# A change to a kernel

A Trainium2 kernel in raw Bass. Each change is traced through the code before it is run; then its result is given, and at the end why.

## The inputs

From the reference program:

~~~python
kernel_name = 'mk_gnn_resnorm_d1_gnn_r8_9aa351'
~~~

The reference program's inputs, by name, type and shape:

~~~text
x: float32 [4096, 512]
src: int32 [131072]
dst: int32 [131072]
edge_attr_8: float32 [131072, 8]
L0_gnn_Wq: float32 [512, 512]
L0_gnn_bq: float32 [512]
L0_gnn_Wk: float32 [512, 512]
L0_gnn_bk: float32 [512]
L0_gnn_Wv: float32 [512, 512]
L0_gnn_bv: float32 [512]
L0_gnn_Wo: float32 [512, 512]
L0_gnn_bo: float32 [512]
L0_gnn_ln1_g: float32 [512]
L0_gnn_ln1_b: float32 [512]
L0_gnn_ln2_g: float32 [512]
L0_gnn_ln2_b: float32 [512]
L0_gnn_W1: float32 [512, 1024]
L0_gnn_b1: float32 [1024]
L0_gnn_W2: float32 [1024, 512]
L0_gnn_b2: float32 [512]
~~~

## The kernel

This version passes the check below. Parts that the changes do not touch are left out, as marked.

~~~python
from contextlib import ExitStack
import concourse.bass as bass
from concourse import mybir
F32 = mybir.dt.float32
BF16 = mybir.dt.bfloat16
I32 = mybir.dt.int32
I16 = mybir.dt.int16
ALU = mybir.AluOpType
ACT = mybir.ActivationFunctionType
AX = mybir.AxisListType
P = 128
HEADS = 8
GROUP = 8
SUB = GROUP // 2
STREAMS = 8
SIDE = STREAMS // 2
REC = 12
LO = 64
EPS = 1e-5
PAIRS = GROUP // 2
PEEL = 5
RING = 3
FRONT = PEEL * GROUP
PAD_BIAS = -3.0e38
FLOOR = -1.0e38
TINY = 1.0e-30
HBUF = 4
RESET_AT = 240
SEED = float(0x5F3759DF - (1 << 31))
WHOLE = 12582912.0
NO_COL = 1 << 20
def layer_kernel(nc, x, src, dst, edge_bias, Wq, bq, Wk, bk, Wv, bv, Wo, bo, ln1_g, ln1_b,
                 ln2_g, ln2_b, W1, b1, W2, b2, out):
    L, C = x.shape
    E = src.shape[0]
    HID = W1.shape[1]
    D = C // HEADS
    NT = L // P
    KT = C // P
    HT = HID // P
    HI = L // LO
    COLS = E // P
    STEPS = COLS // STREAMS
    SPI = STEPS // NT
    TB = COLS // P
    RPP = L // P
    NAREA = (E // GROUP + 6 * L) // PEEL
    NBLK = NAREA * PEEL
    SH = SUB * HEADS
    FOLD = P // SH
    PADN = 80
    SCALE = float(D) ** -0.5
# ... lines 53 to 56 left out
    srcT = nc.dram_tensor("srcT", [COLS, P], I16, kind="Internal").ap()
    hiT = nc.dram_tensor("hiT", [COLS, P], I16, kind="Internal").ap()
    records = nc.dram_tensor("records", [NBLK * GROUP, REC], F32, kind="Internal").ap()
    row_info = nc.dram_tensor("row_info", [L, 4], F32, kind="Internal").ap()
    row_key = nc.dram_tensor("row_key", [L], F32, kind="Internal").ap()
    bias_rows = nc.dram_tensor("bias_rows", [3, 3 * C], BF16, kind="Internal").ap()
    q_rows = nc.dram_tensor("q_rows", [L, C], F32, kind="Internal").ap()
    x_rows = nc.dram_tensor("x_rows", [L, 2 * C], F32, kind="Internal").ap()
    kv = nc.dram_tensor("kv", [L, 2 * C], F32, kind="Internal").ap()
    blocks = records.rearrange("(n g) r -> n (g r)", g=GROUP)
    areas = records.rearrange("(n g) r -> n (g r)", g=FRONT)
    with ExitStack() as ctx:
        def sb(name, shape, dt=F32):
            return ctx.enter_context(nc.sbuf_tensor(name, shape, dt))
        def sem(name):
            return ctx.enter_context(nc.semaphore(name))
        HALF = GROUP * 2 * C
        region_a = sb("region_a", [P, RING * HALF])
        KV = [region_a[:, r * HALF:(r + 1) * HALF].rearrange("p (s c) -> p s c", s=GROUP) for r in range(RING)]
        pos_a = [0]
        def early(words):
            v = region_a[:, pos_a[0]:pos_a[0] + words]
            pos_a[0] += words
            return v
# ... lines 81 to 97 left out
        REGION_C = 17536
        region_c = sb("region_c", [P, REGION_C])
        pos_c = [0]
        def part(words):
            v = region_c[:, pos_c[0]:pos_c[0] + words]
            pos_c[0] += words
            return v
# ... lines 105 to 125 left out
        info_w = part(4 * LO)[0:HI, :].rearrange("h (l w) -> h l w", w=4)
        iota_f = part(P)
        key_col = part(RPP)
        rank_f, rank_t, rank_p = part(1), part(1), part(1)
# ... lines 130 to 135 left out
        pos_c[0] = 0
        row_q = part(2 * C)
        rec_all = part(4 * FRONT * REC).rearrange("p (s r) -> p s r", r=REC)
        x_w = part(2 * C)
        turned_in, turned_out = part(C), part(C)
        att, z2n = turned_in, turned_in
        attT, z2T = turned_out, part(C)
        s_all, z2 = part(2 * C), part(C)
        hT = part(HID)
        prods = part(GROUP * C).rearrange("p (s c) -> p s c", s=GROUP)
        vw = part(GROUP * C).rearrange("p (s c) -> p s c", s=GROUP)
        scT_sb, vT_sb = part(2 * P), part(C)
        assert max(used_sort, pos_c[0]) <= REGION_C
        pos_i = [sb(f"pos_i{i}", [P, STREAMS], I32) for i in range(2)]
        part_i = sb("part_i", [P, 1], I32)
        part_f = sb("part_f", [P, 1])
        side_i = sb("side_i", [P, 1], I32)
        side_f = sb("side_f", [P, 1])
        ones_bf = sb("ones_bf", [3, P], BF16)
        ident = sb("ident", [P, P])
        fold = sb("fold", [P, SH])
        quarter_f = sb("quarter_f", [P, 1])
        quarter_i = sb("quarter_i", [P, 1], I32)
        eps_t = sb("eps_t", [P, 1])
        offs = sb("offs", [HI, 1])
        ng_f = sb("ng_f", [NT, 1])
        ng_i = sb("ng_i", [NT, 1], I32)
        counts = sb("counts", [1, NT + 1], I32)[:, :]
        ln1_cols = sb("ln1_cols", [P, 2, KT])
        ln2_cols = sb("ln2_cols", [P, 2, KT])
        b1_col = sb("b1_col", [P, HT])
        b1_half = sb("b1_half", [P, HT])
        stats = sb("stats", [P, 6])
        mv = sb("mv", [P, 4])
        var_w = sb("var_w", [P, 1])
        root = sb("root", [P, 1])
        root_t = sb("root_t", [P, 1])
        std = sb("std", [P, 1])
        rstd = sb("rstd", [P, 2])
        row_all = sb("row_all", [P, NT, 4])
        row_w = sb("row_w", [P, 4])
        row_l = sb("row_l", [P, 4])
        row_x = sb("row_x", [P, 1], I32)
        page = sb("page", [P, 1])
        past = sb("past", [P, 1])
        area_i = sb("area_i", [P, 1], I32)
        cols = [sb(f"cols{r}", [P, GROUP], I32) for r in range(RING)]
        out_idx = sb("out_idx", [P, 1], I32)
        sc = sb("sc", [P, GROUP + 1, HEADS])
        pr = sb("pr", [P, GROUP + 2, HEADS])
        m_run = sb("m_run", [P, HEADS])
        l_run = sb("l_run", [P, HEADS])
        l_inv = sb("l_inv", [P, HEADS])
        singles = [ctx.enter_context(nc.psum_tensor(f"bank{i}", [P, 512], F32)) for i in range(4)]
        wide_ps = [ctx.enter_context(nc.psum_tensor(f"wide{b}", [P, 2, 512], F32)) for b in range(2)]
        bank = [singles[0], wide_ps[1][:, 0, :], singles[1], singles[2], singles[3], wide_ps[0][:, 0, :], wide_ps[0][:, 1, :], wide_ps[1][:, 1, :]]
        hist_ps = bank[3][0:HI, :]
        count_ps = bank[0][:, 0:SIDE * LO]
        turn_ps = bank[2]
        rows_ps = bank[0][:, SIDE * LO:SIDE * LO + NT * 4]
        qkv_ps = [bank[3], bank[4], bank[3]]
        scT_ps, sc_ps = bank[0][:, 0:2 * P], bank[0][:, 2 * P:2 * P + 2 * SH]
        vT_ps, acc_ps = bank[1], bank[7]
        wo_ps, q_ps = turn_ps, bank[3]
        h_ps = bank[5:7]
        y_ps, pv_ps = h_ps[0], bank[4][:, 0:(GROUP - 4) * HEADS].rearrange("p (s h) -> p s h", h=HEADS)
        names = """kv00 kv01 kv02 kv03 kv10 kv11 kv12 kv13 kv20 kv21 kv22 kv23 more_loaded rec_loaded src_loaded edges_loaded weights_loaded consts_a pad_ready
            table_cleared bias_cut bias_out bias_in hist_in hist_turned keys_ready turned turned_sb turned_out onehots_free onehots_ready hist_done prefix_in
            prefix_out info_ready info_out keys_loaded srcb0 srcb1 srcb_used hit_ready g_done sel_free oh1_ready
            counted1 table_ready pos_ready rec_ready scat0 scat1 x_loaded stats1 std1 z1_ready z1_turned z1_sb x_out
            qkv_done qkv_sb qkv_out place_ready placed rows_ready ng_turned ng_ready ng_out phase1_dve phase1_act
            phase1_pe weights2 q_loaded xb_ready xb_loaded cols_ready cols_free row_ready prods_a prods_b scT_ready
            scT_sb_ready sc_summed sc_ready p_ready v_pair0 v_pair1 v_pair2 v_pair3 summed0 summed1 summed2 summed3 landed0 landed1 landed2 landed3 vT_sb_ready acc_ready acc_taken
            att_ready att_turned
            att_sb wo_done z2_ready z2_turned z2_sb h_done0 h_done1 h_act0 h_act1 h_ready0 h_ready1 y_done y_taken out_ready out_sent consts_c
            s_ready quiet restarted pool_held dve_held sp_held""".split()
        S = {n: sem(n) for n in names}
        SRCB = [S["srcb0"], S["srcb1"]]
        SCAT = [S["scat0"], S["scat1"]]
        DMA_COUNTS = [S[f"kv{r}{pair}"] for r in range(RING) for pair in range(PAIRS)] + [S["more_loaded"]]
        H_ACT, H_READY = [S["h_act0"], S["h_act1"]], [S["h_ready0"], S["h_ready1"]]
        H_DONE = [S["h_done0"], S["h_done1"]]
        LANDED = [S[f"landed{pair}"] for pair in range(PAIRS)]
        V_READY = [S[f"v_pair{pair}"] for pair in range(PAIRS)]
        SUMMED = [S[f"summed{pair}"] for pair in range(PAIRS)]
        PRODS = [S["prods_a"], S["prods_b"]]
        KVS = [[S[f"kv{h}{pair}"] for pair in range(PAIRS)] for h in range(RING)]
        block = ctx.enter_context(nc.Block())
        def load_count(eng, t):
            return eng.value_load(counts[0:1, bass.ds(t, 1)], min_val=3, max_val=NBLK)
        def count_after(eng, t):
            return load_count(eng, eng.snap(nc.s_assert_within(t + 1, 1, NT, skip_runtime_bounds_check_because="t is a tile")))
        def tiles(eng):
            if eng.engine == mybir.EngineType.PE:
                return nc.Fori(0, NT, engines=[eng.engine], hint_back_edge=True)
            return nc.Fori(0, NT, engines=[eng.engine], head_slot={eng.engine: 0})
        def further(eng, n, body):
            with eng.If(n > 3):
                with nc.Fori(3, n, engines=[eng.engine], head_slot={eng.engine: 0} if eng.engine == mybir.EngineType.PE else None) as i:
                    body(i)
            eng.nop()
        @block.sync
        def _(sp):
# ... lines 239 to 249 left out
            for to, b in ((bo_all, bo), (b2_all, b2)):
                sp.dma_start(to, b.rearrange("(a n) -> a n", a=1).broadcast_to([P, C])).then_inc(S["weights_loaded"], 16)
            with nc.allow_non_contiguous_dma(reason="vectors of a few KB to columns"):
                for to, (g, b) in ((ln1_cols, (ln1_g, ln1_b)), (ln2_cols, (ln2_g, ln2_b))):
                    sp.dma_start(to[:, 0, :], g.rearrange("(k p) -> p k", p=P)).then_inc(S["weights_loaded"], 16)
                    sp.dma_start(to[:, 1, :], b.rearrange("(k p) -> p k", p=P)).then_inc(S["weights_loaded"], 16)
                sp.dma_start(b1_col[:, :], b1.rearrange("(k p) -> p k", p=P)).then_inc(S["weights_loaded"], 16)
            sp.wait_ge(S["turned_sb"], 2)
            for to, of in ((srcT, qx_row), (hiT, kv_row)):
                sp.dma_start(to.rearrange("(b c) e -> c b e", c=P),
                             of.bitcast(I16)[:, 0:COLS].rearrange("p (b e) -> p b e", b=TB)).then_inc(S["turned_out"], 16)
            sp.wait_ge(S["info_ready"], 1)
            sp.dma_start(row_info.rearrange("(h l) w -> h (l w)", h=HI),
# ... lines 263 to 277 left out
            def load_chunks(st, b):
                sp.wait_ge(S["srcb_used"], st + 1)
                sp.dma_start(srcb[b], chunk[bass.ds(st, 1), :].broadcast_to([P, STREAMS * P])).then_inc(SRCB[b], 16)
                for side in range(2):
                    of = slice(side * SIDE * P, (side + 1) * SIDE * P)
                    sp.dma_start(hib[b][side * HI:(side + 1) * HI, :], chunk_hi[bass.ds(st, 1), of].broadcast_to([HI, SIDE * P])).then_inc(SRCB[b], 16)
            sp.dma_start(x_in, x[0:P, :]).then_inc(S["x_loaded"], 16)
            for b in range(2):
# ... lines 286 to 316 left out
            def arrived(r):
# ... lines 318 to 327 left out
                for pair in range(PAIRS):
                    sp.wait_ge(KVS[r][pair], sp.snap(need))
                    sp.sem_inc(LANDED[pair], 1)
                sp.sem_inc(S["cols_free"], 1)
# ... lines 332 to 346 left out
        def _(pool):
            def hold(semaphore, value):
                pool.wait_ge(semaphore, value)
                pool.sem_inc(S["pool_held"], 1)
            pool.iota(iota_i[:, :], pattern=[[1, P]], base=0, channel_multiplier=0).then_inc(S["consts_a"], 1)
            pool.iota(part_i[:, :], pattern=[[0, 1]], base=0, channel_multiplier=1).then_inc(S["consts_a"], 1)
            pool.iota(rid_i[:, :], pattern=[[1, LO]], base=0, channel_multiplier=LO).then_inc(S["consts_a"], 1)
            pool.memset(pad_rec[:, :, 0:HEADS], PAD_BIAS).then_inc(S["pad_ready"], 1)
            pool.memset(pad_rec[:, :, HEADS:HEADS + 1].bitcast(I32), NO_COL).then_inc(S["pad_ready"], 1)
            pool.memset(pad_rec[:, :, HEADS + 1:REC], 0.0).then_inc(S["pad_ready"], 1)
            pool.memset(rec_w[0][:, :, HEADS + 1:REC], 0.0).then_inc(S["consts_c"], 1)
            pool.memset(rec_w[1][:, :, HEADS + 1:REC], 0.0).then_inc(S["consts_c"], 1)
            pool.memset(region_a[:, used_early:], 0.0).then_inc(S["consts_c"], 1)
            pool.wait_ge(S["consts_c"], 3)
# ... lines 361 to 382 left out
            pool.reg_mov(now, 1)
            def take_rows(to, of):
                pool.tensor_copy(to, of).then_inc(S["row_ready"], 1)
                pool.reg_add(n_row, n_row, 1)
                hold(S["row_ready"], pool.snap(n_row))
            def load_tile(u):
                pool.indirect_dma_start(rec_all[:, u * FRONT:(u + 1) * FRONT, :].rearrange("p s r -> p (s r)"), None, areas,
                                        bass.IndirectOffsetOnAxis(ap=row_w[:, 1:2].bitcast(I32), axis=0)).then_inc(S["rec_loaded"], 16)
                pool.indirect_dma_start(row_q[:, u * C:(u + 1) * C], None, q_rows,
                                        bass.IndirectOffsetOnAxis(ap=row_w[:, 0:1].bitcast(I32), axis=0)).then_inc(S["q_loaded"], 16)
            def load_x(u):
                take_rows(row_x[:, :], tile_row(u)[:, 0:1])
                pool.indirect_dma_start(x_w, None, x_rows, bass.IndirectOffsetOnAxis(ap=row_x[:, 0:1], axis=0)).then_inc(S["xb_loaded"], 16)
            def send(u):
                pool.indirect_dma_start(out, bass.IndirectOffsetOnAxis(ap=out_idx[:, 0:1], axis=0), s_all[:, u * C:(u + 1) * C], None).then_inc(S["out_sent"], 16)
            def tile_row(u):
                return row_all[:, u, :].rearrange("p a w -> p (a w)").bitcast(I32)
            def late_page(t):
                take_rows(row_l[:, :].bitcast(I32), tile_row(bass.ds(t, 1)))
                with pool.If(pool.snap(pages) > 0):
                    pool.tensor_scalar(page[:, :], page[:, :], 1.0, None, ALU.add).then_inc(S["row_ready"], 1)
                with pool.Else():
                    pool.memset(page[:, :], 1.0).then_inc(S["row_ready"], 1)
# ... lines 406 to 410 left out
                hold(S["row_ready"], pool.snap(n_row))
                pool.tensor_scalar(area_i[:, :], row_l[:, 1:2].bitcast(I32), page[:, 0:1], past[:, 0:1], ALU.add, ALU.max).then_inc(S["row_ready"], 1)
                pool.reg_add(n_row, n_row, 1)
                hold(S["row_ready"], pool.snap(n_row))
                pool.reg_add(n_late, n_late, 1)
                def load(at):
                    pool.indirect_dma_start(rec_all[:, at * FRONT:(at + 1) * FRONT, :].rearrange("p s r -> p (s r)"), None, areas,
                                            bass.IndirectOffsetOnAxis(ap=area_i[:, 0:1], axis=0)).then_inc(S["more_loaded"], 16)
# ... lines 419 to 426 left out
            def reset():
                with pool.If(pool.snap(since) >= RESET_AT):
                    pool.reg_add(n_resets, n_resets, 1)
                    hold(S["quiet"], pool.snap(n_resets))
                    pool.drain()
                    pool.dma_reset(range(DMA_COUNTS[0].num, DMA_COUNTS[-1].num + 1))
                    pool.sem_clear(range(DMA_COUNTS[0].num, DMA_COUNTS[-1].num + 1))
                    pool.reg_mov(n_late, 0)
                    pool.reg_mov(since, 0)
                    pool.drain().then_inc(S["restarted"], 1)
                pool.reg_add(since, since, 1)
            def take_cols(r, of):
                pool.tensor_copy(cols[r][:, :], rec_all[:, bass.ds(pool.snap(of, min_val=0, max_val=4 * FRONT - GROUP), GROUP), HEADS].bitcast(I32)
                                 ).then_inc(S["cols_ready"], 1)
# ... lines 441 to 461 left out
            def tail_rows(t):
                with pool.If(t > 3):
                    pool.reg_add(n_sent, n_sent, 1)
                    hold(S["out_ready"], pool.snap(n_sent))
                    with pool.If(pool.snap(side) > 0):
                        send(1)
                    with pool.Else():
                        send(0)
                pool.nop()
            def tail_input(t):
                with pool.If(t > 1):
                    pool.reg_add(n_x, n_x, 1)
                    hold(S["s_ready"], pool.snap(n_x))
                    load_x(bass.ds(pool.snap(nc.s_assert_within(t - 2, 0, NT - 3, skip_runtime_bounds_check_because="the If has t > 1")), 1))
                pool.nop()
            def next_tile(t):
                with pool.If(t < NT - 1):
                    hold(S["q_loaded"], t * 16 + 16)
                    coming = pool.snap(nc.s_assert_within(t + 1, 1, NT - 1, skip_runtime_bounds_check_because="the If has t < NT - 1"))
                    take_rows(row_w[:, :].bitcast(I32), tile_row(bass.ds(coming, 1)))
                    with pool.If(pool.snap(side) > 0):
                        load_tile(0)
                    with pool.Else():
                        load_tile(1)
                    pool.reg_mov(count, load_count(pool, coming))
                pool.nop()
# ... lines 488 to 530 left out
        def _(act):
# ... lines 532 to 541 left out
            with tiles(act) as it:
                def table(j):
                    st = it * SPI + j
                    act.wait_ge(S["counted1"], st + 1)
                    act.wait_ge(S["g_done"], st)
                    act.copy(table_sb, count_ps).then_inc(S["table_ready"], 1)
                def fill(j):
                    st = it * SPI + j
                    act.wait_ge(SCAT[j % 2], (it * (SPI // 2) + j // 2) * 16 * STREAMS)
                    act.copy(rec_w[j % 2][:, :, 0:HEADS],
                             edge_sb[:, bass.ds(st * (STREAMS * HEADS), STREAMS * HEADS)].rearrange("p (s h) -> p s h", s=STREAMS)
                             )
                    act.copy(rec_w[j % 2][:, :, HEADS:HEADS + 1].rearrange("p s o -> p (s o)").bitcast(I32),
                             dst_i[:, bass.ds(st * STREAMS, STREAMS)]).then_inc(S["rec_ready"], 1)
                act.wait_ge(S["stats1"], it + 1)
                act.activation(std[:, :], mv[:, 1:2], ACT.Sqrt, bias=eps_t[:, :]).then_inc(S["std1"], 1)
                table(0)
                fill(0)
# ... lines 560 to 565 left out
                def keep(w):
                    act.wait_ge(S["qkv_done"], it * 3 + w + 1)
                    act.activation(rows[w], qkv_ps[w][:, :], ACT.Copy, scale=SCALE if w == 0 else 1.0).then_inc(S["qkv_sb"], 1)
                for j in range(1, SPI):
                    table(j)
# ... lines 571 to 590 left out
            def take_scT():
                act.wait_ge(S["scT_ready"], now)
                act.wait_ge(S["sc_summed"], groups)
                act.copy(scT_sb, scT_ps).then_inc(S["scT_sb_ready"], 1)
            def take_vT():
                act.wait_ge(SUMMED[3], now)
                act.wait_ge(S["acc_ready"], groups)
                act.copy(vT_sb, vT_ps[:, :]).then_inc(S["vT_sb_ready"], 1)
            def exponents():
                act.wait_ge(S["sc_ready"], now)
                act.activation(pv_ps, sc[:, 3:GROUP - 1, :], ACT.Exp)
                act.activation(pr[:, 0:GROUP + 1, :], sc[:, :, :], ACT.Exp).then_inc(S["p_ready"], 1)
                act.drain()
            def weigh(pair, reg, freed, t=None, first=False):
                v_part = region_a[:, bass.ds(act.snap(reg, min_val=0, max_val=(RING - 1) * HALF), HALF)].rearrange("p (s c) -> p s c", s=GROUP)
                act.wait_ge(SUMMED[pair], freed)
                for s in (2 * pair, 2 * pair + 1):
                    if s == 1:
                        if first:
                            with act.If(t > 0):
                                take_vT()
                        else:
                            take_vT()
                    for hd in range(HEADS):
                        of = slice(hd * D, (hd + 1) * D)
                        last = act.activation(vw[:, s, of], v_part[:, s, C + hd * D:C + (hd + 1) * D], ACT.Copy, scale=pr[:, s + 1, hd:hd + 1])
                last.then_inc(V_READY[pair], 1)
            def turn_att(k):
                act.wait_ge(S["att_turned"], k)
                act.copy(attT, turn_ps[:, :]).then_inc(S["att_sb"], 1)
            def turn_z2(k):
                act.wait_ge(S["z2_turned"], k + 1)
                for c in range(KT):
                    last = act.activation(z2T[:, c * P:(c + 1) * P], turn_ps[:, c * P:(c + 1) * P], ACT.Identity,
                                          bias=ln2_cols[:, 1, c:c + 1], scale=ln2_cols[:, 0, c:c + 1])
                last.then_inc(S["z2_sb"], 1)
            def hidden(k, a):
                if a == 0:
                    act.wait_ge(S["y_done"], k)
                act.wait_ge(H_DONE[a], k)
                for c in range(HT // 2):
                    ps = h_ps[a][:, c * P:(c + 1) * P]
                    half_b = b1_half[:, a * HT // 2 + c:a * HT // 2 + c + 1]
                    act.activation(hT[:, a * HID // 2 + c * P:a * HID // 2 + (c + 1) * P], ps, ACT.Identity, bias=half_b, scale=0.5)
                    last = act.activation(ps, ps, ACT.Tanh, bias=half_b, scale=0.5)
                last.then_inc(H_ACT[a], 1)
            def body(t, i):
# ... lines 638 to 644 left out
                if i is None:
                    with act.If(t > 0):
                        weigh(3, was, groups)
                else:
                    weigh(3, was, groups)
                act.drain()
# ... lines 651 to 683 left out
        def _(dve):
            def hold(semaphore, value):
                dve.wait_ge(semaphore, value)
                dve.sem_inc(S["dve_held"], 1)
            dve.wait_ge(S["consts_a"], 3)
            dve.tensor_copy(iota_f[:, :], iota_i[:, :])
            dve.tensor_copy(part_f[:, :], part_i[:, :])
            dve.tensor_copy(rid_f[:, :], rid_i[:, :])
            dve.memset(zeros_bf[:, :], 0.0)
            dve.memset(ones_bf[:, :], 1.0)
            dve.memset(ones_lo[:, :], 1.0)
            dve.memset(eps_t[:, :], EPS)
            dve.drain()
            dve.tensor_scalar(quarter_i[:, :], part_i[:, :], FOLD.bit_length() - 1, None, ALU.arith_shift_right)
            dve.drain()
            dve.tensor_copy(quarter_f[:, :], quarter_i[:, :])
            dve.tensor_scalar(side_i[:, :], part_i[:, :], HI - 1, None, ALU.bitwise_and)
            dve.drain()
            dve.tensor_copy(side_f[:, :], side_i[:, :])
            dve.tensor_scalar(shifted[:, :], iota_f[:, :], -float(HI), part_f[:, 0:1], ALU.add, ALU.is_equal)
            dve.tensor_scalar(fold[:, :], iota_f[:, 0:SH], quarter_f[:, 0:1], None, ALU.is_equal)
            dve.tensor_scalar(ident[:, :], iota_f[:, :], part_f[:, 0:1], None, ALU.is_equal)
            dve.tensor_scalar(tri[:, :], iota_f[:, :], part_f[:, 0:1], None, ALU.is_lt)
            dve.tensor_scalar(triT[:, :], iota_f[:, :], part_f[:, 0:1], None, ALU.is_gt)
            dve.wait_ge(S["src_loaded"], 16)
            dve.tensor_copy(src_f, int_a)
            dve.tensor_scalar(int_b, int_a, LO.bit_length() - 1, None, ALU.arith_shift_right)
            dve.drain()
            dve.tensor_copy(hi_f, int_b)
            dve.tensor_copy(hi_b, int_b)
            dve.drain()
            dve.tensor_scalar(int_b, int_a, LO - 1, None, ALU.bitwise_and)
            dve.drain()
            dve.tensor_copy(lo_b, int_b)
            dve.tensor_copy(bins[:, :, :], iota_f[:, 0:LO].unsqueeze(2).broadcast_to([P, LO, STREAMS]))
            dve.drain()
            dve.drain().then_inc(S["keys_ready"], 1)
            def one_hots(b, c0):
                dve.tensor_tensor(hi_oh[b][:, :, :], hi_b[:, bass.ds(c0, STREAMS)].unsqueeze(1).broadcast_to([P, HI, STREAMS]),
                                  bins[:, 0:HI, :], ALU.is_equal)
                return dve.tensor_tensor(lo_oh[b][:, :, :], lo_b[:, bass.ds(c0, STREAMS)].unsqueeze(1).broadcast_to([P, LO, STREAMS]),
                                         bins[:, :, :], ALU.is_equal)
            with dve.Fori(0, STEPS // HBUF) as i:
                for b in range(HBUF):
# ... lines 728 to 733 left out
            dve.drain()
            dve.tensor_reduce(deg[:, :], hist[:, :, :].rearrange("h s l -> h l s"), AX.X, ALU.add)
            dve.drain()
            dve.tensor_scalar(deg_i[:, :], deg[:, :], float(GROUP - 1), None, ALU.add)
            dve.drain()
            dve.tensor_scalar(nb_i[:, :], deg_i[:, :], GROUP.bit_length() - 1, None, ALU.arith_shift_right)
            dve.drain()
            dve.tensor_scalar(width[:, :], nb_i[:, :], 1.0 / PEEL, (3.0 - PEEL) / PEEL, ALU.mult, ALU.add)
            dve.drain()
            dve.tensor_scalar(width[:, :], width[:, :], WHOLE, WHOLE, ALU.add, ALU.subtract)
            dve.drain()
            dve.tensor_scalar(width[:, :], width[:, :], 1.0, None, ALU.add)
            dve.drain()
            dve.tensor_tensor_scan(cum[:, :], ones_lo[:, :], width[:, :], 0.0, ALU.mult, ALU.add)
            dve.drain()
            dve.tensor_copy(offs[:, :], cum[:, LO - 1:LO]).then_inc(S["prefix_in"], 1)
            dve.tensor_tensor(blk[:, :], cum[:, :], width[:, :], ALU.subtract)
            dve.drain()
            dve.wait_ge(S["prefix_out"], 1)
            dve.tensor_scalar(blk[:, :], blk[:, :], turn_ps[0:HI, 0:1], None, ALU.add)
            dve.drain()
            dve.tensor_scalar(start_tab[:, 0, :], blk[:, :], float(FRONT), None, ALU.mult)
            dve.drain()
            for s in range(1, STREAMS):
                dve.tensor_tensor(start_tab[:, s, :], start_tab[:, s - 1, :], hist[:, s - 1, :], ALU.add)
                dve.drain()
            dve.tensor_copy(info_w[:, :, 0], rid_f[:, :])
# ... lines 761 to 783 left out
            def hits(b, n):
                dve.wait_ge(SRCB[b], n * 48)
                dve.tensor_scalar(hitT[b], hib[b], side_f[:, 0:1], None, ALU.is_equal).then_inc(S["hit_ready"], 1)
            hits(0, 1)
            with tiles(dve) as it:
                def step(j):
# ... lines 790 to 811 left out
                    dve.wait_ge(SCAT[b], (it * (SPI // 2) + j // 2) * 16 * STREAMS)
                    dve.tensor_tensor(pos_i[b][:, :], base_w[:, :], rank_w[:, :], ALU.add).then_inc(S["pos_ready"], 1)
                dve.wait_ge(S["x_loaded"], it * 16 + 16)
                dve.bn_stats(stats[:, :], x_in)
                dve.drain()
                dve.bn_aggr(mv[:, 0:2], stats[:, :]).then_inc(S["stats1"], 1)
                dve.wait_ge(S["x_out"], it * 16)
                dve.tensor_tensor(xb_row[:, 0:C], x_in, bo_all, ALU.add)
                dve.tensor_tensor(xb_row[:, C:2 * C], x_in, b2_all, ALU.add).then_inc(S["xb_ready"], 1)
                step(0)
                dve.wait_ge(S["std1"], it + 1)
# ... lines 823 to 826 left out
                step(1)
                dve.tensor_scalar(greater, keys_all, key_col[:, bass.ds(it, 1)], 0.0, ALU.is_gt, ALU.add, accum_out=rank_f)
                dve.drain()
                dve.tensor_scalar(rank_t, rank_f, 1.0 / P, 0.5 / P - 0.5, ALU.mult, ALU.add)
                dve.drain()
                dve.tensor_scalar(rank_t, rank_t, WHOLE, WHOLE, ALU.add, ALU.subtract)
                dve.drain()
                dve.scalar_tensor_tensor(rank_p, rank_t, -float(P), rank_f, ALU.mult, ALU.add)
                dve.drain()
                dve.wait_ge(S["placed"], it)
                dve.tensor_scalar(place_oh, iota_f[:, :], rank_p, None, ALU.is_equal)
                dve.scalar_tensor_tensor(tile_info[:, :, :], iota_f[:, 0:NT].unsqueeze(2).broadcast_to([P, NT, 4]), rank_t,
                                         info_sb[:, bass.ds(it, 1), :].broadcast_to([P, NT, 4]), ALU.is_equal, ALU.mult).then_inc(S["place_ready"], 1)
                for j in range(2, SPI):
                    step(j)
# ... lines 842 to 849 left out
            dve.memset(counts, 3)
            dve.tensor_reduce(ng_f[:, :], turn_ps[0:NT, 0:P], AX.X, ALU.max)
            dve.drain()
            dve.tensor_scalar(ng_i[:, :], ng_f[:, :], 3.0, None, ALU.max).then_inc(S["ng_ready"], 1)
# ... lines 854 to 856 left out
            groups, now, at, was, off, front, page_left, late, count, coming, q_at, older, oldest, sent, bias_at = (dve.alloc_register(f"dve_{n}") for n in (
                "groups", "now", "at", "was", "off", "front", "page_left", "late", "count", "coming", "q_at", "older", "oldest", "sent", "bias_at"))
            for r in (groups, at, was, off, front, late, q_at, older, oldest, sent):
                dve.reg_mov(r, 0)
            dve.reg_mov(now, 1)
            for sem_of in ("v_pair1", "v_pair2"):
                dve.sem_inc(S[sem_of], RING)
            dve.sem_inc(S["s_ready"], 1)
            dve.sem_inc(S["acc_taken"], 2)
            def slots(reg):
                return region_a[:, bass.ds(dve.snap(reg, min_val=0, max_val=(RING - 1) * HALF), HALF)].rearrange("p (s c) -> p s c", s=GROUP)
            def heads(ap):
                return ap.rearrange("p (h d) -> p h d", h=HEADS)
            def products():
                kv_in = slots(at)
                dve.wait_ge(S["scT_ready"], groups)
                for pair in range(PAIRS):
                    of = slice(2 * pair, 2 * pair + 2)
                    dve.wait_ge(LANDED[pair], now)
                    last = dve.tensor_tensor(prods[:, of, :], kv_in[:, of, 0:C],
                                             q_ps[:, :].unsqueeze(1).broadcast_to([P, 2, C]), ALU.mult)
                    if pair % 2:
                        last.then_inc(PRODS[pair // 2], 1)
            def weigh():
                kv_in = slots(was)
                dve.wait_ge(S["p_ready"], groups)
                for s in range(2, GROUP - 2, 2):
                    dve.wait_ge(SUMMED[s // 2], groups)
                    dve.tensor_tensor(vw[:, s:s + 2, :].rearrange("p s (h d) -> p s h d", h=HEADS),
                                      kv_in[:, s:s + 2, C:2 * C].rearrange("p s (h d) -> p s h d", h=HEADS),
                                      pv_ps[:, s - 2:s, :].unsqueeze(3).broadcast_to([P, 2, HEADS, D]),
                                      ALU.mult).then_inc(V_READY[s // 2], 1)
            def scale():
                dve.wait_ge(S["acc_ready"], groups)
                dve.tensor_tensor(heads(acc_ps[:, :]), heads(acc_ps[:, :]), pr[:, 0, :].unsqueeze(2).broadcast_to([P, HEADS, D]),
                                  ALU.mult).then_inc(S["acc_taken"], 1)
            def add_weights():
                dve.tensor_tensor(pr[:, GROUP + 1, :], l_run[:, :], pr[:, 0, :], ALU.mult)
                dve.drain()
                dve.tensor_reduce(l_run[:, :], pr[:, 1:GROUP + 2, :].rearrange("p s h -> p h s"), AX.X, ALU.add)
            def first_weights():
                dve.tensor_reduce(l_run[:, :], pr[:, 1:GROUP + 1, :].rearrange("p s h -> p h s"), AX.X, ALU.add)
            def finish(k):
                dve.tensor_scalar(l_inv[:, :], l_run[:, :], TINY, None, ALU.max)
                dve.drain()
                dve.reciprocal(l_inv[:, :], l_inv[:, :])
                dve.drain()
                dve.wait_ge(S["z2_turned"], k)
                dve.wait_ge(S["acc_ready"], groups)
                dve.tensor_tensor(heads(att), heads(acc_ps[:, :]), l_inv[:, :].unsqueeze(2).broadcast_to([P, HEADS, D]), ALU.mult).then_inc(S["att_ready"], 1)
                dve.drain().then_inc(S["acc_taken"], 1)
            def softmax(bias):
                dve.wait_ge(S["sc_summed"], groups)
                dve.tensor_tensor(sc[:, 1:GROUP + 1, :], sc_ps.rearrange("p (s h) -> p s h", s=GROUP), bias, ALU.add)
                dve.drain()
                dve.tensor_reduce(m_run[:, :], sc[:, :, :].rearrange("p s h -> p h s"), AX.X, ALU.max)
                dve.drain()
                dve.tensor_tensor(sc[:, :, :], sc[:, :, :], m_run[:, :].unsqueeze(1).broadcast_to([P, GROUP + 1, HEADS]),
                                  ALU.subtract).then_inc(S["sc_ready"], 1)
                dve.drain()
            def silu(k, a):
                of = slice(a * HID // 2, (a + 1) * HID // 2)
                dve.wait_ge(H_ACT[a], k)
                dve.scalar_tensor_tensor(hT[:, of], h_ps[a][:, :], 1.0, hT[:, of], ALU.add, ALU.mult).then_inc(H_READY[a], 1)
            def summed(reg):
                return s_all[:, bass.ds(dve.snap(reg, min_val=0, max_val=C), C)]
            def take_y(k, s_w):
                dve.wait_ge(S["y_done"], k + 1)
                dve.tensor_tensor(s_w, s_w, y_ps[:, :], ALU.add).then_inc(S["y_taken"], 1)
                dve.drain()
            def last_norm(u, s_w):
                dve.bn_stats(stats[:, :], s_w)
                dve.drain()
                dve.bn_aggr(mv[:, 2:4], stats[:, :])
                dve.drain()
                inverse_root(1)
                dve.tensor_copy(out_idx[:, :], row_all[:, u, 0].bitcast(I32))
                dve.tensor_scalar(s_w, s_w, mv[:, 2:3], rstd[:, 1:2], ALU.subtract, ALU.mult)
                dve.drain().then_inc(S["out_ready"], 1)
            def inverse_root(of):
                dve.tensor_scalar(var_w[:, :], mv[:, 2 * of + 1:2 * of + 2], EPS, None, ALU.add)
                dve.drain()
                dve.tensor_scalar(root[:, :].bitcast(I32), var_w[:, :].bitcast(I32), -0.5, SEED, ALU.mult, ALU.add)
                for three in (3.0, 12.0, 768.0):
                    dve.drain()
                    dve.scalar_tensor_tensor(root_t[:, :], root[:, :], var_w[:, 0:1], root[:, :], ALU.mult, ALU.mult)
                    dve.drain()
                    dve.scalar_tensor_tensor(root[:, :], root_t[:, :], -three, root[:, :], ALU.add, ALU.mult)
                dve.drain()
                dve.tensor_scalar(rstd[:, of:of + 1], root[:, :], 2.0 ** -13, None, ALU.mult)
                dve.drain()
            def middle(k):
                dve.wait_ge(S["xb_loaded"], k * 16)
                dve.wait_ge(S["wo_done"], k)
                dve.tensor_tensor(z2, wo_ps[:, :], x_w[:, 0:C], ALU.add)
                dve.drain()
                dve.bn_stats(stats[:, :], z2)
                dve.drain()
                dve.bn_aggr(mv[:, 0:2], stats[:, :])
                dve.drain()
                inverse_root(0)
                dve.tensor_scalar(z2n, z2, mv[:, 0:1], rstd[:, 0:1], ALU.subtract, ALU.mult).then_inc(S["z2_ready"], 1)
            def residual(s_w):
                dve.tensor_tensor(s_w, z2, x_w[:, C:2 * C], ALU.add).then_inc(S["s_ready"], 1)
                dve.drain()
            def body(t, stage):
                if stage == 0:
                    hold(S["q_loaded"], t * 16 + 16)
                    dve.tensor_copy(q_ps[:, :], row_q[:, bass.ds(dve.snap(q_at, min_val=0, max_val=C), C)])
                    dve.drain()
                products()
                if stage == 0:
                    with dve.If(t > 0):
                        weigh()
                        scale()
                        add_weights()
                        dve.drain()
                    with dve.If(t > 2):
                        dve.reg_add(oldest, oldest, 1)
                        silu(dve.snap(oldest), 1)
                    dve.memset(sc[:, 0, :], FLOOR)
                else:
                    weigh()
                    dve.tensor_copy(sc[:, 0, :], m_run[:, :])
                if stage == 1:
                    with dve.If(t > 2):
                        take_y(dve.snap(oldest), summed(dve.snap(dve.snap(q_at) * -1 + C)))
                    with dve.If(t > 0):
                        finish(t)
                    first_weights()
                    dve.drain()
                if stage == 2:
                    scale()
                    add_weights()
                    with dve.If(t > 1):
                        silu(dve.snap(older), 0)
                    dve.drain()
                if stage == 3:
                    scale()
                    add_weights()
                    dve.drain()
                dve.reg_add(groups, groups, 1)
                dve.reg_add(now, now, 1)
# ... lines 1000 to 1003 left out
                if stage < 3:
                    page_in = rec_all[:, bass.ds(dve.snap(front, min_val=0, max_val=FRONT), FRONT), 0:HEADS]
                    softmax(page_in[:, stage * GROUP:(stage + 1) * GROUP, :])
                else:
                    dve.reg_mov(bias_at, off)
                    dve.reg_add(off, off, GROUP)
                    dve.reg_sub(page_left, page_left, 1)
                    with dve.If(dve.snap(page_left) < 1):
                        dve.reg_mov(off, dve.snap(dve.snap(late) + 2 * FRONT))
                        dve.reg_mov(late, dve.snap(dve.snap(late) * -1 + FRONT))
                        dve.reg_mov(page_left, PEEL)
                    softmax(rec_all[:, bass.ds(dve.snap(bias_at, min_val=0, max_val=4 * FRONT - GROUP), GROUP), 0:HEADS])
                if stage == 0:
                    with dve.If(t > 1):
# ... lines 1018 to 1045 left out
            def half(u):
                return s_all[:, (u % 2) * C:(u % 2 + 1) * C]
# ... lines 1048 to 1068 left out
        def _(pe):
# ... lines 1070 to 1079 left out
            def count(b):
                for s in range(SIDE):
                    for side in range(2):
                        last = pe.matmul(count_ps[side * HI:(side + 1) * HI, s * LO:(s + 1) * LO], hi_oh[b][:, :, side * SIDE + s],
                                         lo_oh[b][:, :, side * SIDE + s], start=False, stop=True, skip_group_check=True)
                return last
# ... lines 1086 to 1096 left out
            pe.wait_ge(S["prefix_in"], 1)
            pe.matmul(turn_ps[0:HI, 0:1], triT[0:HI, 0:HI], offs[:, :], start=True, stop=True).then_inc(S["prefix_out"], 1)
            pe.wait_ge(S["info_ready"], 1)
            pe.matmul(bank[0][:, 0:SIDE * LO + NT * 4], zeros_bf[:, 0:P], zeros_bf[:, 0:SIDE * LO + NT * 4], start=True, stop=True)
            for side, of in enumerate((ident, shifted)):
                last = pe.matmul(count_ps, of[0:HI, :], start_tab[:, side * SIDE:(side + 1) * SIDE, :].rearrange("h s l -> h (s l)"),
                                 start=False, stop=True, skip_group_check=True)
            last.then_inc(S["counted1"], 1)
            pe.wait_ge(S["weights_loaded"], 16 * 13)
            pe.wait_ge(S["bias_in"], 16)
            pe.sem_inc(S["sel_free"], 1)
            with tiles(pe) as it:
                def place():
                    pe.wait_ge(S["place_ready"], it + 1)
                    pe.matmul(rows_ps, place_oh, tile_info[:, :, :].rearrange("p t w -> p (t w)"), start=False, stop=True,
                              skip_group_check=True).then_inc(S["placed"], 1)
                def step(j):
                    st = it * SPI + j
# ... lines 1115 to 1118 left out
                    for s in range(SIDE):
                        for side in range(2):
                            rows = slice(side * HI, (side + 1) * HI)
                            last = pe.matmul(wide_ps[b][:, side, s * LO:(s + 1) * LO], hitT[b][rows, s * P:(s + 1) * P],
                                             table_sb[rows, s * LO:(s + 1) * LO], start=True, stop=True)
                    last.then_inc(S["g_done"], 1)
                    pe.wait_ge(S["oh1_ready"], st + 1)
# ... lines 1126 to 1128 left out
                def project(w):
                    pe.wait_ge(S["qkv_sb"], it * 3 + w // 2)
                    pe.matmul(qkv_ps[w][:, :], ones_bf[:, :], bias_bf[:, w * C:(w + 1) * C], start=True, stop=False)
                    for c in range(KT):
                        last = pe.matmul(qkv_ps[w][:, :], zT1[:, c * P:(c + 1) * P], Wqkv[:, w, c, :],
                                         start=False, stop=c == KT - 1)
                    last.then_inc(S["qkv_done"], 1)
                step(0)
                pe.wait_ge(S["z1_ready"], it + 1)
                for c in range(KT):
                    last = pe.transpose(turn_ps[:, c * P:(c + 1) * P], z1[:, c * P:(c + 1) * P], ident[:, :])
                last.then_inc(S["z1_turned"], 1)
                for j in range(1, SPI):
                    step(j)
                    if j == 1:
                        pe.wait_ge(S["z1_sb"], it + 1)
                    project(j - 1)
                for w in range(SPI - 1, 3):
                    project(w)
            pe.wait_ge(S["rows_ready"], 1)
            pe.wait_ge(S["z1_sb"], NT)
            pe.transpose(turn_ps[0:NT, 0:P], widest, ident[:, :]).then_inc(S["ng_turned"], 1)
            pe.wait_ge(S["qkv_done"], 3 * NT)
            pe.sem_inc(S["phase1_pe"], 1)
            pe.wait_ge(S["qkv_sb"], 3 * NT)
            pe.wait_ge(S["sel_free"], STEPS + 1)
            pe.wait_ge(S["ng_out"], 16)
            groups, now, ahead, count, coming, older, oldest = (pe.alloc_register(f"pe_{n}") for n in ("groups", "now", "ahead", "count", "coming", "older", "oldest"))
            pe.reg_mov(older, 0)
            pe.reg_mov(oldest, 0)
            pe.reg_mov(groups, 0)
            pe.reg_mov(now, 1)
            pe.reg_mov(ahead, RING)
            for sem_of in ("y_taken", "y_done", "z2_turned", "acc_ready", "summed0", "summed1", "summed2", "summed3"):
                pe.sem_inc(S[sem_of], 1)
            prod_cols = prods.rearrange("p s (h j i) -> p i (s h) j", h=HEADS, j=FOLD)
            def sum_d(a):
                if a == 0:
                    pe.wait_ge(S["scT_sb_ready"], groups)
                    pe.wait_ge(S["sc_ready"], groups)
                pe.wait_ge(PRODS[a], now)
                for i in range(D // FOLD):
                    last = pe.matmul(scT_ps[:, a * P:(a + 1) * P], prod_cols[:, i, a * SH:(a + 1) * SH], ident[:, :],
                                     start=i == 0, stop=i == D // FOLD - 1, is_transpose=True)
                if a == 1:
                    last.then_inc(S["scT_ready"], 1)
            def turn_scores():
                pe.wait_ge(S["scT_sb_ready"], now)
                for a in range(2):
                    last = pe.matmul(sc_ps[:, a * SH:(a + 1) * SH], scT_sb[:, a * P:(a + 1) * P], fold[:, :], start=True, stop=True)
                last.then_inc(S["sc_summed"], 1)
            def sum_v(pair):
                if pair == 0:
                    pe.wait_ge(S["vT_sb_ready"], groups)
                pe.wait_ge(V_READY[pair], ahead)
                for s in (2 * pair, 2 * pair + 1):
                    for c in range(KT):
                        last = pe.matmul(vT_ps[:, c * P:(c + 1) * P], vw[:, s, c * P:(c + 1) * P], ident[:, :],
                                         start=s == 0 and c == 0, stop=s == GROUP - 1, is_transpose=True,
                                         skip_group_check=True)
                last.then_inc(SUMMED[pair], 1)
            def turn_sum(first=False):
                pe.wait_ge(S["vT_sb_ready"], groups)
                pe.wait_ge(S["acc_taken"], groups)
                for c in range(KT):
                    last = pe.matmul(acc_ps[:, c * P:(c + 1) * P], vT_sb[:, c * P:(c + 1) * P], ident[:, :],
                                     start=first and c == 0, stop=c == KT - 1, is_transpose=True, skip_group_check=True)
                last.then_inc(S["acc_ready"], 1)
            def turn_att(k):
                pe.wait_ge(S["att_ready"], k)
                for c in range(KT):
                    last = pe.transpose(turn_ps[:, c * P:(c + 1) * P], att[:, c * P:(c + 1) * P], ident[:, :])
                last.then_inc(S["att_turned"], 1)
            def out_proj(k):
                pe.wait_ge(S["weights2"], 48)
                pe.wait_ge(S["att_sb"], k)
                for c in range(KT):
                    last = pe.matmul(wo_ps[:, :], attT[:, c * P:(c + 1) * P], Wo_sb[:, c, :], start=c == 0, stop=c == KT - 1)
                last.then_inc(S["wo_done"], 1)
            def turn_z2(k):
                pe.wait_ge(S["z2_ready"], k)
                for c in range(KT):
                    last = pe.transpose(turn_ps[:, c * P:(c + 1) * P], z2n[:, c * P:(c + 1) * P], ident[:, :])
                last.then_inc(S["z2_turned"], 1)
            def up(k, a):
                if a == 0:
                    pe.wait_ge(S["z2_sb"], k)
                    pe.wait_ge(S["y_taken"], k)
                for m in range(a * HT // 2, (a + 1) * HT // 2):
                    for c in range(KT):
                        last = pe.matmul(h_ps[m // 4][:, (m % 4) * P:(m % 4 + 1) * P], W1_sb[:, c, m * P:(m + 1) * P],
                                         z2T[:, c * P:(c + 1) * P], start=c == 0, stop=c == KT - 1)
                last.then_inc(H_DONE[a], 1)
            def down(k, a):
                pe.wait_ge(H_READY[a], k)
                for m in range(a * HT // 2, (a + 1) * HT // 2):
                    last = pe.matmul(y_ps[:, :], hT[:, m * P:(m + 1) * P], W2_sb[:, m, :], start=m == 0, stop=m == HT - 1)
                if a == 1:
                    last.then_inc(S["y_done"], 1)
# ... lines 1228 to 1304 left out
_INS = ["x", "src", "dst", "edge_attr_8"] + ["L0_gnn_" + n for n in (
    "Wq", "bq", "Wk", "bk", "Wv", "bv", "Wo", "bo", "ln1_g", "ln1_b", "ln2_g", "ln2_b", "W1", "b1", "W2", "b2")]
def kernel(**inputs):
# ... lines 1308 to 1313 left out
    for name in _INS:
        a = _np.ascontiguousarray(inputs[name])
        arrays[f"in_{name}_dram"] = a
        args.append(nc.dram_tensor(f"in_{name}_dram", a.shape, _mybir.dt.from_np(a.dtype), kind="ExternalInput").ap())
    shape = inputs["x"].shape
    args.append(nc.dram_tensor("out_0_dram", shape, _mybir.dt.float32, kind="ExternalOutput").ap())
# ... lines 1320 to 1323 left out
~~~

## The check

Each version is built for the chip and then run in the instruction-level simulator with its race detector on. The run must end, and the outputs must be finite and agree with the reference within bounds. A version can fail by a data race, a semaphore race, a deadlock, NaN or inf, wrong values, a read of memory that it has not written, or a refusal by the build. The simulator fills memory that was never written with NaN and refuses most reads of bytes that still belong to an earlier tile.

## Change 1, to the kernel above

~~~diff
--- before.py
+++ after.py
@@ -154,7 +154,9 @@
         ones_bf = sb("ones_bf", [3, P], BF16)
         ident = sb("ident", [P, P])
         fold = sb("fold", [P, SH])
+        fold_far = sb("fold_far", [P, SH // 2])
         quarter_f = sb("quarter_f", [P, 1])
+        eighth_f = sb("eighth_f", [P, 1])
         quarter_i = sb("quarter_i", [P, 1], I32)
         eps_t = sb("eps_t", [P, 1])
         offs = sb("offs", [HI, 1])
@@ -702,6 +704,11 @@
             dve.tensor_copy(side_f[:, :], side_i[:, :])
             dve.tensor_scalar(shifted[:, :], iota_f[:, :], -float(HI), part_f[:, 0:1], ALU.add, ALU.is_equal)
             dve.tensor_scalar(fold[:, :], iota_f[:, 0:SH], quarter_f[:, 0:1], None, ALU.is_equal)
+            dve.tensor_scalar(quarter_i[:, :], quarter_i[:, :], 1, None, ALU.arith_shift_right)
+            dve.drain()
+            dve.tensor_copy(eighth_f[:, :], quarter_i[:, :])
+            dve.drain()
+            dve.tensor_scalar(fold_far[:, :], iota_f[:, 0:SH // 2], eighth_f[:, 0:1], None, ALU.is_equal)
             dve.tensor_scalar(ident[:, :], iota_f[:, :], part_f[:, 0:1], None, ALU.is_equal)
             dve.tensor_scalar(tri[:, :], iota_f[:, :], part_f[:, 0:1], None, ALU.is_lt)
             dve.tensor_scalar(triT[:, :], iota_f[:, :], part_f[:, 0:1], None, ALU.is_gt)
@@ -875,8 +882,8 @@
                     dve.wait_ge(LANDED[pair], now)
                     last = dve.tensor_tensor(prods[:, of, :], kv_in[:, of, 0:C],
                                              q_ps[:, :].unsqueeze(1).broadcast_to([P, 2, C]), ALU.mult)
-                    if pair % 2:
-                        last.then_inc(PRODS[pair // 2], 1)
+                    if pair in (1, 2):
+                        last.then_inc(PRODS[pair - 1], 1)
             def weigh():
                 kv_in = slots(was)
                 dve.wait_ge(S["p_ready"], groups)
@@ -906,6 +913,8 @@
                 dve.tensor_tensor(heads(att), heads(acc_ps[:, :]), l_inv[:, :].unsqueeze(2).broadcast_to([P, HEADS, D]), ALU.mult).then_inc(S["att_ready"], 1)
                 dve.drain().then_inc(S["acc_taken"], 1)
             def softmax(bias):
+                dve.tensor_reduce(sc_ps[:, SH + SH // 2:], prods[:, GROUP - 2:, :].rearrange("p s (h d) -> p (s h) d", h=HEADS), AX.X, ALU.add)
+                dve.drain()
                 dve.wait_ge(S["sc_summed"], groups)
                 dve.tensor_tensor(sc[:, 1:GROUP + 1, :], sc_ps.rearrange("p (s h) -> p s h", s=GROUP), bias, ALU.add)
                 dve.drain()
@@ -975,6 +984,7 @@
                         dve.reg_add(oldest, oldest, 1)
                         silu(dve.snap(oldest), 1)
                     dve.memset(sc[:, 0, :], FLOOR)
+                    dve.drain()
                 else:
                     weigh()
                     dve.tensor_copy(sc[:, 0, :], m_run[:, :])
@@ -1161,22 +1171,24 @@
             pe.reg_mov(ahead, RING)
             for sem_of in ("y_taken", "y_done", "z2_turned", "acc_ready", "summed0", "summed1", "summed2", "summed3"):
                 pe.sem_inc(S[sem_of], 1)
-            prod_cols = prods.rearrange("p s (h j i) -> p i (s h) j", h=HEADS, j=FOLD)
+            prod_cols = prods[:, 0:SUB, :].rearrange("p s (h j i) -> p i (s h) j", h=HEADS, j=FOLD)
+            prod_far = prods[:, SUB:SUB + 2, :].rearrange("p s (h j i) -> p i (s h) j", h=HEADS, j=2 * FOLD)
             def sum_d(a):
                 if a == 0:
                     pe.wait_ge(S["scT_sb_ready"], groups)
                     pe.wait_ge(S["sc_ready"], groups)
                 pe.wait_ge(PRODS[a], now)
-                for i in range(D // FOLD):
-                    last = pe.matmul(scT_ps[:, a * P:(a + 1) * P], prod_cols[:, i, a * SH:(a + 1) * SH], ident[:, :],
-                                     start=i == 0, stop=i == D // FOLD - 1, is_transpose=True)
+                parts = D // FOLD // (a + 1)
+                for i in range(parts):
+                    of = prod_far[:, i] if a else prod_cols[:, i]
+                    last = pe.matmul(scT_ps[:, a * P:(a + 1) * P], of, ident[:, :],
+                                     start=i == 0, stop=i == parts - 1, is_transpose=True)
                 if a == 1:
                     last.then_inc(S["scT_ready"], 1)
             def turn_scores():
                 pe.wait_ge(S["scT_sb_ready"], now)
-                for a in range(2):
-                    last = pe.matmul(sc_ps[:, a * SH:(a + 1) * SH], scT_sb[:, a * P:(a + 1) * P], fold[:, :], start=True, stop=True)
-                last.then_inc(S["sc_summed"], 1)
+                pe.matmul(sc_ps[:, 0:SH], scT_sb[:, 0:P], fold[:, :], start=True, stop=True)
+                pe.matmul(sc_ps[:, SH:SH + SH // 2], scT_sb[:, P:2 * P], fold_far[:, :], start=True, stop=True).then_inc(S["sc_summed"], 1)
             def sum_v(pair):
                 if pair == 0:
                     pe.wait_ge(S["vT_sb_ready"], groups)
~~~

### Trace

1. Hunks in order.
 - New SBUF tensors `fold_far` [128, SH//2] and `eighth_f` [128, 1].
 - DVE setup shifts `quarter_i` once more and builds `fold_far`.
 - `products` moves the PRODS increments to pairs 1 and 2.
 - `softmax` gains a DVE `tensor_reduce` from `prods` slots 6 and 7 into `sc_ps[:, SH + SH // 2:]`, plus a drain.
 - Stage 0 gains a drain after `dve.memset(sc[:, 0, :], FLOOR)`.
 - PE: `prod_cols` is limited to slots 0-3, and `prod_far` covers slots 4 and 5. `sum_d(1)` uses half as many parts. `turn_scores` writes 32 and then 16 columns of `sc_ps`.

2. Shapes. SUB = 4, HEADS = 8, SH = 32 and FOLD = 128 // 32 = 4. Each of two y banks is 512 wide, so C = 512 and D = 64. For a = 0 there are 16 parts, each `prod_cols[:, i]` of [128, 32, 4], which is 128 columns. For a = 1, `prod_far` has j = 8 and i = 8, and each part is [128, 16, 8], again 128 columns. `parts` = 64 // 4 // 2 = 8, matching i. The merge (s h) is uniform, since the s stride 512 is 8 heads of 64. The transposed sum uses the same flags as before over fewer terms. These shapes agree.

3. Is `fold_far` right? `quarter_i` is partition >> 2, and one more shift gives partition >> 3, values 0 to 15. `is_equal` against iota columns 0-15 gives the map from row (s h)*8 + j to s h. The second matmul gives 16 columns at `sc_ps[:, 32:48]`, slots 4 and 5. Does the in-place shift disturb `quarter_f`? Its copy is issued earlier, and a `dve.drain()` stands between, after `side_i`. The shift, copy and compare each have a drain between them. PE uses `fold_far` only in the last phase, after `keys_ready` and many later handshakes; the write precedes `dve.drain().then_inc(S["keys_ready"], 1)`. Setup is sound. The new SBUF is 64 + 4 bytes per partition before padding, a small growth.

4. Do the PRODS increments mean the right data? Pair 1 increments PRODS[0] after slots 2 and 3; the earlier slots 0 and 1 were written before on the in-order DVE. Pair 2 increments PRODS[1] after slots 4 and 5. That is one increment each per group, so `pe.wait_ge(PRODS[a], now)` sees 1 at the first group and 2 at the second. Pair 3 is no longer read by PE. Its LANDED wait is kept. The counts hold.

5. Does the DVE reduce read slots 6 and 7 too early? The Trainium skill warns that the pipeline flush does not protect a same-engine read after write. At stage 0 the new `dve.drain()` follows `products`. Stages 1, 2 and 3 each have a `dve.drain()` in their branch before `groups` is advanced. The drain after the reduce covers the following read of `sc_ps`. The next `products` overwrites slots 6 and 7 only after that drain. No fault on these bytes.

6. Is the reduce legal? The input is [128, 16, 64] fp32 in SBUF, and the output is 16 fp32 columns 48:64 of `sc_ps` in PSUM. VectorE may write 4-byte dtypes there. The score columns are then 0-31 from fold, 32-47 from fold_far and 48-63 from the reduce, 64 in all, matching (s h) for 8 slots. A `start=True` matmul clears bits, not data, so columns 48-63 survive. Numerically the result is right.

7. What else uses that bank? `scT_ps, sc_ps = bank[0][:, 0:2 * P], bank[0][:, 2 * P:2 * P + 2 * SH]`. Both are in one 2 KiB bank across all four quadrants. PE writes it in `sum_d` and `turn_scores`, ACT reads it in `take_scT`, and in `softmax` DVE formerly touched it only after `dve.wait_ge(S["sc_summed"], groups)`. The new reduce is in front of that wait.

8. First group by hand. `groups` is 0 and `now` is 1. DVE increments PRODS[0] to 1, then PRODS[1] to 1 after pair 2. PE can issue `sum_d(0)` and `sum_d(1)` into bank 0 columns 0-255 at once. DVE does pair 3, the memset and the drain, advances `groups` to 1, and enters `softmax`, writing bank 0 columns 304-319. Between the PRODS[1] increment and this write, what makes DVE wait for PE's 24 transposing matmuls, ACT's copy of `scT_ps` or the two `turn_scores` matmuls? `LANDED[3]` concerns DMA only, and at t = 0 the If with `weigh` is skipped. `scT_ready` was awaited at `groups` = 0, before the products. Nothing orders them.

9. A middle group, `groups` = 5 before the advance, stage 1 or later. DVE waits `p_ready` 5, `SUMMED` 5 and `acc_ready` 5. `p_ready` 5 belongs to the previous group's exponents. `SUMMED` and `acc_ready` carry a seed of 1 from PE, so 5 means four earlier sums. None counts the sixth `scT_ready`, `scT_sb_ready` or `sc_summed`. The sixth `turn_scores` waits only for ACT's sixth copy, while the reduce runs at its own pace. The last group has the same relation. The body of PE is left out, but its order cannot make DVE wait.

10. Do disjoint columns excuse this? The Trainium skill's PSUM page states that two different engines on one bank and quadrant collide even at disjoint columns. It asks for semaphores by bank, and says a colliding VectorE write is mostly dropped. The passing code orders by bank here: `sum_d(0)` waits for `sc_ready` before it writes `scT_ps`, whose bytes DVE does not read in `softmax`. So the reduce against PE writes, and against ACT's read of `scT_ps`, is an unordered bank conflict.

11. Remaining places. `sc_summed` is still incremented once, on the second matmul, and earlier matmuls finish in order. `scT_ready` is still once, at a = 1. The counts stay balanced, so no hang appears. No unwritten bytes of `sc_ps` are read: 0:48 come from PE, 48:64 from DVE.

12. Weighing. Arithmetic, counts and same-engine hazards close. The one fault is the reduce into bank 0 ahead of `sc_summed`, unordered against PE and ACT from the first group onward. Stale or dropped scores would be a consequence on the chip, but the conflict is met first. The forecast is a PSUM bank conflict reported as a data race; the doubt is whether the detector treats disjoint columns of one bank as a conflict.

Verdict before the run: it fails with a data race (chance of passing: 17 in 100).

### Result

The version failed with a data race.

~~~text
PsumBankConflict: PSUM bank conflict (core 0): DVE WRITE(bank0) and the earlier PE WRITE(bank0) both use PSUM bank 0, partitions 0-31, and nothing orders them: the earlier instruction is PE instruction #3762 and engine DVE is only synchronized with PE instructions through #3736.
Prior Instruction I-3820 :  PE Matmult out=[dt.float32@bank0_set+288:[[512, 128], [1, 16]]] in=[dt.float32@fold_far_set:[[16, 128], [1, 16]], dt.float32@region_c_set+16384:[[17536, 128], [1, 128]]] start_tensor_calc=True stop_tensor_calc=True tile_size=(128, 128) tile_position=(0, 0)  update:S[sc_summed]++1
Current Instruction I-2819 : DVE TensorReduce out=[dt.float32@bank0_set+304:[[512, 128], [1, 16]]] in=[dt.float32@region_c_set+11136:[[17536, 128], [64, 16], [1, 64]]] op=AluOpType.add axis=AxisListType.X 
~~~

## Trying a fix

Steps 7 to 10 found it: the DVE TensorReduce into bank0+304 precedes its `sc_summed` wait. The earlier write, PE #3762, is the `fold_far` matmul at bank0+288; DVE is synchronized only through #3736. The reduce must follow that wait, which also covers ACT's `take_scT` read.

~~~diff
--- before.py
+++ after.py
@@ -914,7 +914,7 @@
                 dve.drain().then_inc(S["acc_taken"], 1)
             def softmax(bias):
+                dve.wait_ge(S["sc_summed"], groups)
                 dve.tensor_reduce(sc_ps[:, SH + SH // 2:], prods[:, GROUP - 2:, :].rearrange("p s (h d) -> p (s h) d", h=HEADS), AX.X, ALU.add)
                 dve.drain()
-                dve.wait_ge(S["sc_summed"], groups)
                 dve.tensor_tensor(sc[:, 1:GROUP + 1, :], sc_ps.rearrange("p (s h) -> p s h", s=GROUP), bias, ALU.add)
                 dve.drain()
~~~

The wait orders the reduce after both `turn_scores` matmuls and, through `scT_sb_ready`, after ACT's copy. The next `sum_d(0)` waits for `sc_ready`, incremented after the reduce and its drains, so the other side closes too. No semaphore count or space changes, and the matmuls wait for nothing behind the moved reduce, so no deadlock follows. The remaining doubt is a second fault beyond the first group, hidden so far; a pass is likely. Chance of passing: 88 in 100.

The patched version passed the check.

The run confirms that the reduce behind the `sc_summed` wait passes; the patched version was not run on a chip. The patch cures the fault and keeps the rest of the change. It gives up the reduce's overlap with PE's matmuls and ACT's copy of this group. Reducing into SBUF before the wait is another place to mend. The added stage 0 drain was not tested alone.

## Why change 1 failed

The deciding rule is the Trainium skill's PSUM page's: two engines on one bank and quadrant must be ordered, even at disjoint columns. Before the change, DVE's first softmax access to this bank stood behind `sc_summed`.

A chip would be harmed if the accesses overlapped: that page reports `PSUM_COLLISION`, with colliding VectorE writes mostly dropped (not run here).

The trace in hindsight. The forecast before the first run was right. Steps 7, 8 and 10 decided it. Recounted, 16 + 8 = 24 transposing matmuls and columns 304 to 319 hold.

Step 2 has one false premise, "Each of two y banks is 512 wide": `y_ps` is `h_ps[0]`, one bank. C = 512 still holds: 8 heads times the message's 64. Step 9 goes too far with "its order cannot make DVE wait": matmuls complete in program order, so DVE's waits on `SUMMED` and `acc_ready` also cover every PE matmul issued before those increments. Whether this group's `sum_d` and `turn_scores` are among them depends on the PE body, which is not printed. For middle and last groups the claim is therefore unproven; the first group, in step 8, suffices. Step 8 itself rests on lines 1000 to 1003, which are left out between the advance of `groups` and `softmax`; that no wait there closes the gap is shown by the message, not by the printed code.

The result settles the doubt in step 12: the detector does treat disjoint columns of one bank as a conflict. The conflict with ACT's read of `scT_ps` from step 10 is unordered by the same code, but no message names it. The patched version has neither, since its reduce stands behind the wait, and `sc_summed` follows `scT_sb_ready`.

To carry over. When a change adds a VectorE access to a PSUM bank that TensorE or ScalarE also uses, check that it is ordered after their earlier accesses and before their later ones wherever they share the bank and a 32-partition quadrant, even if the columns are disjoint. If it is not, add or move a wait, or put the result in SBUF.
